# A change to a kernel

A Trainium2 kernel in raw Bass. Each change is traced through the code before it is run; then its result is given, and at the end why.

## The inputs

The reference program's inputs, by name, type and shape:

~~~text
dense_ctx: float32 [512, 16]
ids: int32 [512, 39]
tbl_0: float32 [1000, 16]
tbl_1: float32 [12500, 16]
tbl_2: float32 [1000, 16]
tbl_3: float32 [12500, 16]
tbl_4: float32 [12500, 16]
tbl_5: float32 [12500, 16]
tbl_6: float32 [125000, 16]
tbl_7: float32 [1250, 16]
tbl_8: float32 [125000, 16]
tbl_9: float32 [12500, 16]
tbl_10: float32 [1250, 16]
tbl_11: float32 [12500, 16]
tbl_12: float32 [125000, 16]
tbl_13: float32 [12500, 16]
tbl_14: float32 [1000, 16]
tbl_15: float32 [125000, 16]
tbl_16: float32 [125000, 16]
tbl_17: float32 [1000, 16]
tbl_18: float32 [1250, 16]
tbl_19: float32 [1250, 16]
tbl_20: float32 [125000, 16]
tbl_21: float32 [1000, 16]
tbl_22: float32 [125000, 16]
tbl_23: float32 [12500, 16]
tbl_24: float32 [125000, 16]
tbl_25: float32 [12500, 16]
tbl_26: float32 [1250, 16]
tbl_27: float32 [12500, 16]
tbl_28: float32 [12500, 16]
tbl_29: float32 [1000, 16]
tbl_30: float32 [1000, 16]
tbl_31: float32 [12500, 16]
tbl_32: float32 [125000, 16]
tbl_33: float32 [1000, 16]
tbl_34: float32 [1000, 16]
tbl_35: float32 [12500, 16]
tbl_36: float32 [1250, 16]
tbl_37: float32 [12500, 16]
tbl_38: float32 [125000, 16]
W_top1: float32 [272, 512]
b_top1: float32 [512]
W_top2: float32 [512, 256]
b_top2: float32 [256]
W_top3: float32 [256, 1]
L0_rec_W0: float32 [1521, 128]
L0_rec_W1: float32 [4992, 128]
~~~

## The kernel

This version passes the check below.

~~~python
from contextlib import ExitStack
import concourse.bass as bass
from concourse import mybir
F32 = mybir.dt.float32
F32R = mybir.dt.float32r
BF16 = mybir.dt.bfloat16
I32 = mybir.dt.int32
ALU = mybir.AluOpType
ACT = mybir.ActivationFunctionType
P = 128
B, NF, D, O = 512, 39, 16, 128
CTX, H1, H2 = 16, 512, 256
TILE = 128
TILES = B // TILE
PAIRS = NF * (NF + 1) // 2
KT = -(-PAIRS // P)
REM = PAIRS - (KT - 1) * P
LEAP = 32
R = 3 * NF
COLS = 512
GROUPS = TILE * D // COLS
GB = COLS // D
BB = P // D
SUB = GB // BB
MX = NF + 1
SELS = KT + 1
GS = TILES * GROUPS
M1, M2 = H1 // P, H2 // P
STEP = KT
BACK = STEP - 1
ROWS0 = 2 * NF
TURNED = R + BACK
WIN = BACK + NF + 2 * STEP
EARLY = 32
CHUNKS = 4
NR = 6
NH = 3
NL = 2
NE = 2
CH = GS * CHUNKS
def tiles_of(i):
    return (0,) if i == 0 else (2 * i - 1, 2 * i)
def right_index(c):
    return c // CHUNKS * (CHUNKS - 1) + max(c % CHUNKS - 1, 0)
def right_chunk(rc):
    return rc // (CHUNKS - 1) * CHUNKS + 1 + rc % (CHUNKS - 1)
def turns_first(q):
    return q % GROUPS == GROUPS - 1 and q < GS - 1
L2_SHARE = 6
def layer2_part(c):
    t, i = c // (GROUPS * CHUNKS) - 1, c % (GROUPS * CHUNKS) - (CHUNKS + 1)
    if t < 0 or t == TILES - 1 or i < 0:
        return None
    m0 = i * L2_SHARE
    return (t, m0, min(m0 + L2_SHARE, NF)) if m0 < NF else None
def mlp_tile(q):
    return q // GROUPS - 1 if q % GROUPS == GROUPS - 1 and q >= GROUPS else None
def turn_entries():
    tile = [[("tile", t, b) for b in range(4)] for t in range(TILES)]
    group = [[("e", q, 0)] + [("z", q, j) for j in range(SUB)] for q in range(GS)]
    out = tile[0]
    for q in range(GS):
        out = out + (tile[q // GROUPS + 1] if turns_first(q) else []) + (group[q - 1] if q else [])
    return out + group[GS - 1]
def field(m):
    return (m - BACK) % NF
def cin_tower(nc, A, out):
    ctx = ExitStack()
    with ctx:
        def sb(name, shape, dt=F32):
            return ctx.enter_context(nc.sbuf_tensor(name, shape, dt))
        def sem(name):
            return ctx.enter_context(nc.semaphore(name))
        def windows(ap, offset, *dims):
            return bass.AP(ap.tensor, ap.offset + offset, [ap.ap[0]] + [list(d) for d in dims])
        ident = sb("ident", [P, P])
        sel = sb("sel", [NF, SELS, P], BF16)
        pick = sb("pick", [NF, WIN], BF16)
        own = sb("own", [P, BB])
        onehot = sb("onehot", [P, SELS, WIN], BF16)
        wr = sb("wr", [R, KT, 2, O], F32R)
        w1 = sb("w1", [P, NF, O])
        wt1 = sb("wt1", [P, 2, H1])
        wt1_ctx = sb("wt1_ctx", [CTX, H1])
        wt2 = sb("wt2", [P, M1, H2])
        wt3 = sb("wt3", [P, M2])
        b1 = sb("b1", [P, M1])
        b2 = sb("b2", [P, M2])
        ctx_t = sb("ctx_t", [CTX, B])
        ids = sb("ids", [P, TILES, NF], I32)
        emb = sb("emb", [P, NE, NF * D])
        ext = sb("ext", [P, D, TURNED])
        turned = [sb(f"turned{p}", [TURNED, GROUPS, COLS]) for p in range(2)]
        left = [sb(f"left{p}", [R, COLS]) for p in range(NL)]
        prod0 = [sb(f"prod0{p}", [ROWS0, COLS]) for p in range(2)]
        right_all = sb("right", [P, NR * 2, COLS])
        right = [right_all[:, 2 * p:2 * p + 2, :] for p in range(NR)]
        prod_hi_all = sb("prod_hi", [P, NH * 2, COLS], F32R)
        prod_hi = [prod_hi_all[:, 2 * p:2 * p + 2, :] for p in range(NH)]
        prod_lo_all = sb("prod_lo", [P, NH * 2, COLS], F32R)
        prod_lo = [prod_lo_all[:, 2 * p:2 * p + 2, :] for p in range(NH)]
        x1t_sb = [sb(f"x1t_sb{p}", [P, COLS]) for p in range(2)]
        x1_sb = [sb(f"x1_sb{p}", [P, SUB, O]) for p in range(2)]
        diag = [sb(f"diag{p}", [P, SUB, BB, MX]) for p in range(2)]
        z_sb = [sb(f"z_sb{p}", [P, MX, TILE]) for p in range(2)]
        r2_sb = sb("r2_sb", [P, TILE])
        h1_sb = sb("h1_sb", [P, M1, TILE])
        h2_sb = sb("h2_sb", [P, M2, TILE])
        y_sb = sb("y_sb", [1, B])
        from_ctx = sb("from_ctx", [P, M1, B])
        h1_sum = sb("h1_sum", [P, M1, TILE])
        warm = sb("warm", [1, 1])
        spare = right_all[:, :, :].rearrange("p a b -> p (a b)")
        spare_hi = prod_hi_all[:, :, :].rearrange("p a b -> p (a b)")
        spare_lo = prod_lo_all[:, :, :].rearrange("p a b -> p (a b)")
        w0 = spare[:, 0:KT * O]
        w0_mirror = spare[:, KT * O:2 * KT * O]
        w0_parts = spare_hi[:, 0:2 * KT * O].rearrange("p (k h o) -> p k h o", h=2, o=O)
        place = [spare_lo[:, p * STEP * R:(p + 1) * STEP * R] for p in range(3)]
        bank = [ctx.enter_context(nc.psum_tensor(f"bank{n}", [P, 512], F32)) for n in range(8)]
        ps_x = bank[0:2]
        ps_turn = bank[2:5]
        ps_mlp = bank[5]
        ps_left = bank[6:8]
        ps_place = bank[0:7]
        ps_onehot = bank[7]
        ps_last1 = [bank[n][:, 0:TILE] for n in (6, 7, 0, 1)]
        ps_last2 = bank[2:2 + M2]
        ps_last_y = bank[4]
        turn_order = turn_entries()
        def turn_bank(*entry):
            return ps_turn[turn_order.index(entry) % 3]
        def x_bank(q):
            return ps_x[q % 2]
        s_ids = sem("s_ids")
        s_sel = sem("s_sel")
        s_ident = sem("s_ident")
        s_w0 = sem("s_w0")
        s_w1 = sem("s_w1")
        s_ctx_in = sem("s_ctx_in")
        s_wt = sem("s_wt")
        s_ps_onehot = sem("s_ps_onehot")
        s_onehot = sem("s_onehot")
        s_w0_sum = sem("s_w0_sum")
        s_w0_hi = sem("s_w0_hi")
        s_w0_lo = sem("s_w0_lo")
        s_twice = sem("s_twice")
        s_place = sem("s_place")
        s_placed = sem("s_placed")
        s_wr_a = sem("s_wr_a")
        s_wr_d = sem("s_wr_d")
        s_own = sem("s_own")
        s_ones = sem("s_ones")
        s_gather_early = [sem(f"s_gather_early{t}") for t in range(TILES)]
        s_gather = [sem(f"s_gather{t}") for t in range(TILES)]
        s_ext = sem("s_ext")
        s_turn = sem("s_turn")
        s_turned_a = sem("s_turned_a")
        s_turned_d = sem("s_turned_d")
        s_left_in = [sem(f"s_left_in{p}") for p in range(NL)]
        s_right_in = [sem(f"s_right_in{p}") for p in range(NR)]
        s_left_ps = sem("s_left_ps")
        s_prod = sem("s_prod")
        s_hi = sem("s_hi")
        s_lo = sem("s_lo")
        s_l1 = sem("s_l1")
        s_x1t = sem("s_x1t")
        s_xt = sem("s_xt")
        s_x1 = sem("s_x1")
        s_m = sem("s_m")
        s_diag = sem("s_diag")
        s_z = sem("s_z")
        s_z_sb = sem("s_z_sb")
        s_r2 = sem("s_r2")
        s_r2_sb = sem("s_r2_sb")
        s_ctx = sem("s_ctx")
        s_from_ctx = sem("s_from_ctx")
        s_h1_sum = sem("s_h1_sum")
        s_h1 = sem("s_h1")
        s_h1_sb = sem("s_h1_sb")
        s_h2 = sem("s_h2")
        s_h2_sb = sem("s_h2_sb")
        s_y = sem("s_y")
        s_y_sb = sem("s_y_sb")
        s_out = sem("s_out")
        block = ctx.enter_context(nc.Block())
        @block.sync
        def _(sp):
            sp.dma_start(ids[:, :, :], A["ids"].rearrange("(t p) f -> p t f", p=P)).then_inc(s_ids, 16)
            sp.dma_start(sel[:, :, :], A["sel"][0:NF, :, :].bitcast(BF16)).then_inc(s_sel, 16)
            for j0, j1, f0 in ((0, BACK, NF - BACK), (BACK, BACK + NF, 0), (BACK + NF, WIN, 0)):
                sp.dma_start(pick[:, j0:j1], A["sel_m"][0:NF, f0:f0 + j1 - j0].bitcast(BF16)).then_inc(s_sel, 16)
            sp.dma_start(w0, A["w0"].rearrange("p k o -> p (k o)")).then_inc(s_w0, 16)
            sp.dma_start(w0_mirror, A["w0_mirror"].rearrange("p k o -> p (k o)")).then_inc(s_w0, 16)
            sp.dma_start(ident[:, :], A["ident"]).then_inc(s_ident, 16)
            sp.dma_start(wt1_ctx[:, :], A["wt1_ctx"]).then_inc(s_ctx_in, 16)
            sp.dma_start(ctx_t[:, :], A["ctx_t"]).then_inc(s_ctx_in, 16)
            sp.dma_start(b1[:, :], A["b1"]).then_inc(s_ctx_in, 16)
            sp.dma_start(w1[:, :, :], A["w1"]).then_inc(s_w1, 16)
            sp.dma_start(wt1[:, :, :], A["wt1"]).then_inc(s_wt, 16)
            sp.dma_start(wt2[:, :, :], A["wt2"]).then_inc(s_wt, 16)
            sp.dma_start(wt3[:, :], A["wt3"]).then_inc(s_wt, 16)
            sp.dma_start(b2[:, :], A["b2"]).then_inc(s_wt, 16)
            def load_left(q):
                t, g = divmod(q, GROUPS)
                if q >= NL:
                    sp.wait_ge(s_left_ps, q - NL + 1)
                for i in range(3):
                    sp.dma_start(left[q % NL][i * NF:(i + 1) * NF, :],
                                 turned[t % 2][BACK + STEP * i:BACK + STEP * i + NF, g, :],
                                 ).then_inc(s_left_in[q % NL], 16)
            def load_right(c):
                q, i = divmod(c, CHUNKS)
                t, g = divmod(q, GROUPS)
                rc = right_index(c)
                if rc >= NR:
                    sp.wait_ge(s_lo, right_chunk(rc - NR) + 1)
                for n, k in enumerate(tiles_of(i)):
                    sp.dma_start(right[rc % NR][0:R, n, :], turned[t % 2][k:k + R, g, :]).then_inc(s_right_in[rc % NR], 16)
            for q in range(GS):
                if q % GROUPS == 0:
                    sp.wait_ge(s_turned_a, 2 * (q // GROUPS + 1))
                    sp.wait_ge(s_turned_d, 2 * (q // GROUPS + 1))
                load_left(q)
                for i in range(1, CHUNKS):
                    load_right(q * CHUNKS + i)
            sp.wait_ge(s_y_sb, TILES)
            sp.dma_start(out.rearrange("b o -> o b"), y_sb[:, :]).then_inc(s_out, 16)
            sp.wait_ge(s_out, 16)
        @block.gpsimd
        def _(pool):
            pool.wait_ge(s_ids, 16)
            for t in range(TILES):
                if t >= NE:
                    pool.wait_ge(s_ext, 3 * (t - NE + 1))
                for f in range(NF):
                    nc.gpsimd.indirect_dma_start(
                        out=emb[:, t % NE, f * D:(f + 1) * D], out_offset=None, in_=A[f"tbl_{f}"],
                        in_offset=bass.IndirectOffsetOnAxis(ap=ids[:, t, f:f + 1], axis=0),
                    ).then_inc(s_gather_early[t] if f < EARLY else s_gather[t], 16)
        def take_turned(copy, t, b):
            return copy(turned[t % 2][:, :, :].rearrange("r g (j d b) -> r d (g j) b", d=D, b=BB)[:, b * 4:(b + 1) * 4, :, :],
                        turn_bank("tile", t, b)[0:TURNED, :].rearrange("r (d n b) -> r d n b", d=4, b=BB))
        @block.scalar
        def _(act):
            def extend(t):
                if t:
                    act.wait_ge(s_turn, 4 * t)
                fields = emb[:, t % NE, :].rearrange("p (f d) -> p d f", d=D)
                thrice = ext[:, :, BACK:TURNED].rearrange("p d (i f) -> p i d f", i=3)
                for f0, f1, there in ((0, EARLY, s_gather_early[t]), (EARLY, NF, s_gather[t])):
                    act.wait_ge(there, 16 * (f1 - f0))
                    nc.scalar.copy(thrice[:, :, :, f0:f1], fields[:, :, f0:f1].unsqueeze(1).to_broadcast([P, 3, D, f1 - f0]),
                                   ).then_inc(s_ext, 1)
                nc.scalar.copy(ext[:, :, 0:BACK], fields[:, :, NF - BACK:NF]).then_inc(s_ext, 1)
            def take_turned_a(t):
                for b in (0, 2):
                    act.wait_ge(s_turn, 4 * t + b + 1)
                    take_turned(nc.scalar.copy, t, b).then_inc(s_turned_a, 1)
            def take_left(q):
                act.wait_ge(s_left_in[q % NL], 48 * (q // NL + 1))
                if q >= 2:
                    act.wait_ge(s_prod, (q - 1) * CHUNKS)
                nc.scalar.copy(ps_left[q % 2][0:R, :], left[q % NL][0:R, :]).then_inc(s_left_ps, 1)
            def split_hi(c):
                if c >= CH:
                    return
                act.wait_ge(s_prod, c + 1)
                if c >= NH:
                    act.wait_ge(s_l1, c - NH + 1)
                if c % CHUNKS == 0:
                    nc.scalar.copy(prod_hi[c % NH][0:ROWS0, 0, :], prod0[c // CHUNKS % 2][:, :]).then_inc(s_hi, 1)
                else:
                    nc.scalar.copy(prod_hi[c % NH][0:R], right[right_index(c) % NR][0:R]).then_inc(s_hi, 1)
            def take_x1t(q):
                act.wait_ge(s_l1, (q + 1) * CHUNKS)
                nc.scalar.copy(x1t_sb[q % 2][:, :], x_bank(q)[:, :]).then_inc(s_x1t, 1)
            def take_x1(q):
                act.wait_ge(s_xt, q + 1)
                nc.scalar.copy(x1_sb[q % 2][:, :, :],
                               x_bank(q)[:, :].rearrange("p (j o) -> p j o", j=SUB)).then_inc(s_x1, 1)
            def take_z(q, j):
                act.wait_ge(s_z, q * SUB + j + 1)
                t, g = divmod(q, GROUPS)
                b0 = g * GB + j * BB
                nc.scalar.copy(z_sb[t % 2][:, :, b0:b0 + BB].rearrange("n m b -> n b m"),
                               turn_bank("z", q, j)[:, 0:BB * MX].rearrange("n (b m) -> n b m", m=MX)).then_inc(s_z_sb, 1)
            def take_r2(t):
                act.wait_ge(s_r2, t + 1)
                nc.scalar.copy(r2_sb[:, :], ps_mlp[:, 0:TILE]).then_inc(s_r2_sb, 1)
            def take_h1(t):
                act.wait_ge(s_h1_sum, t + 1)
                nc.scalar.activation(h1_sb[:, :, :], h1_sum[:, :, :], ACT.Relu).then_inc(s_h1_sb, 1)
            def take_h2(t):
                act.wait_ge(s_h2, t + 1)
                for m in range(M2):
                    last = nc.scalar.activation(h2_sb[:, m, :], ps_mlp[:, m * TILE:(m + 1) * TILE], ACT.Relu,
                                                bias=b2[:, m:m + 1])
                last.then_inc(s_h2_sb, 1)
            def take_y(t):
                act.wait_ge(s_y, t + 1)
                nc.scalar.copy(y_sb[:, t * TILE:(t + 1) * TILE], ps_mlp[0:1, 0:TILE]).then_inc(s_y_sb, 1)
            act.wait_ge(s_ids, 16)
            nc.scalar.copy(warm[:, :], ids[0:1, 0, 0:1])
            act.wait_ge(s_w0_sum, 1)
            nc.scalar.copy(w0_parts[:, :, 0, :], w0.rearrange("p (k o) -> p k o", o=O)).then_inc(s_w0_hi, 1)
            act.wait_ge(s_ctx_in, 16 * 3)
            for m in range(M1):
                act.wait_ge(s_ctx, m + 1)
                nc.scalar.activation(from_ctx[:, m, :], bank[m][:, :], ACT.Identity,
                                     bias=b1[:, m:m + 1]).then_inc(s_from_ctx, 1)
            act.wait_ge(s_placed, 2 * KT)
            for k in range(0, KT, 2):
                r = ROWS0 if k == 0 else R
                nc.scalar.copy(wr[0:r, k, :, :], ps_place[k][0:r, 0:2 * O].rearrange("p (h o) -> p h o", h=2)).then_inc(s_wr_a, 1)
            extend(0)
            take_turned_a(0)
            take_left(0)
            for c in range(2):
                split_hi(c)
            act.wait_ge(s_wt, 16 * 4)
            for q in range(GS):
                for i in range(CHUNKS):
                    c = q * CHUNKS + i
                    split_hi(c + 2)
                    if q > 0:
                        if i == 0:
                            take_x1t(q - 1)
                        if i == 1:
                            take_x1(q - 1)
                    if i == 1 and q < GS - 1:
                        take_left(q + 1)
                    if q > 0:
                        if i == 3:
                            take_z(q - 1, 0)
                            take_z(q - 1, 1)
                    if q > 1 and i == 0:
                        take_z(q - 2, 2)
                        take_z(q - 2, 3)
                    if i == 0 and turns_first(q):
                        extend(q // GROUPS + 1)
                        take_turned_a(q // GROUPS + 1)
                    before = layer2_part(c - 1) if c else None
                    if before and before[2] == NF:
                        take_r2(before[0])
                    t = mlp_tile(q)
                    if t is not None and i == 2:
                        take_h1(t)
                    if t is not None and i == 3:
                        take_h2(t)
                    if q and mlp_tile(q - 1) is not None and i == 0:
                        take_y(mlp_tile(q - 1))
            take_x1t(GS - 1)
            for j in (2, 3):
                take_z(GS - 2, j)
            take_y(TILES - 2)
            take_x1(GS - 1)
            for j in range(SUB):
                take_z(GS - 1, j)
            take_r2(TILES - 1)
            for m in range(M1):
                act.wait_ge(s_h1, TILES - 1 + m + 1)
                nc.scalar.activation(h1_sb[:, m, :], ps_last1[m], ACT.Relu, bias=b1[:, m:m + 1]).then_inc(s_h1_sb, 1)
            for m in range(M2):
                act.wait_ge(s_h2, TILES - 1 + m + 1)
                nc.scalar.activation(h2_sb[:, m, :], ps_last2[m][:, 0:TILE], ACT.Relu,
                                     bias=b2[:, m:m + 1]).then_inc(s_h2_sb, 1)
            act.wait_ge(s_y, TILES)
            nc.scalar.copy(y_sb[:, B - TILE:B], ps_last_y[0:1, 0:TILE]).then_inc(s_y_sb, 1)
        @block.vector
        def _(dve):
            def take_turned_d(t):
                for b in (1, 3):
                    dve.wait_ge(s_turn, 4 * t + b + 1)
                    take_turned(nc.vector.tensor_copy, t, b).then_inc(s_turned_d, 1)
            def multiply(c):
                if c >= CH:
                    return
                q, i = divmod(c, CHUNKS)
                t, g = divmod(q, GROUPS)
                if i == 0:
                    dve.wait_ge(s_left_ps, q + 1)
                    nc.vector.tensor_tensor(prod0[q % 2][:, :], turned[t % 2][0:ROWS0, g, :], ps_left[q % 2][0:ROWS0, :],
                                            ALU.mult).then_inc(s_prod, 1)
                    return
                rc = right_index(c)
                dve.wait_ge(s_right_in[rc % NR], 32 * (rc // NR + 1))
                nc.vector.tensor_tensor(right[rc % NR][0:R], right[rc % NR][0:R],
                                        ps_left[q % 2][0:R, :].unsqueeze(1).to_broadcast([R, 2, COLS]),
                                        ALU.mult).then_inc(s_prod, 1)
            def split_lo(c):
                if c >= CH:
                    return
                dve.wait_ge(s_hi, c + 1)
                dve.wait_ge(s_prod, c + 1)
                if c % CHUNKS == 0:
                    nc.vector.tensor_tensor(prod_lo[c % NH][0:ROWS0, 0, :], prod0[c // CHUNKS % 2][:, :],
                                            prod_hi[c % NH][0:ROWS0, 0, :].bitcast(F32), ALU.subtract).then_inc(s_lo, 1)
                else:
                    nc.vector.tensor_tensor(prod_lo[c % NH][0:R], right[right_index(c) % NR][0:R],
                                            prod_hi[c % NH][0:R].bitcast(F32), ALU.subtract).then_inc(s_lo, 1)
            def spread(q, j):
                if j == 0:
                    dve.wait_ge(s_m, q + 1)
                if q >= 2:
                    dve.wait_ge(s_z, (q - 2) * SUB + j + 1)
                e_m = turn_bank("e", q, 0)[:, j * NF:(j + 1) * NF].unsqueeze(1)
                nc.vector.tensor_tensor(diag[q % 2][:, j, :, 0:NF], e_m.to_broadcast([P, BB, NF]),
                                        own[:, :].unsqueeze(2).to_broadcast([P, BB, NF]),
                                        ALU.mult).then_inc(s_diag, 1)
            def add_ctx(t):
                dve.wait_ge(s_h1, t + 1)
                nc.vector.tensor_tensor(h1_sum[:, :, :], ps_mlp[:, :].rearrange("p (m b) -> p m b", m=M1),
                                        from_ctx[:, :, t * TILE:(t + 1) * TILE], ALU.add).then_inc(s_h1_sum, 1)
            def meet(k2):
                r = P if k2 < KT - 1 else REM
                for n, (a, b) in enumerate(((0, k2 + 1), (k2 + 1, 0))):
                    e = 2 * k2 + n
                    if e >= 3:
                        dve.wait_ge(s_placed, e - 2)
                    to = place[e % 3][0:r, :]
                    last = nc.vector.tensor_tensor(to.rearrange("p (k i m) -> p k i m", k=STEP, i=3),
                                                   windows(onehot[0:r, a, :], BACK, (0, STEP), (STEP, 3), (1, NF)),
                                                   windows(ps_onehot[0:r, b * WIN:(b + 1) * WIN], 0,
                                                           (1, STEP), (0, 3), (1, NF)), ALU.mult)
                    if n:
                        last.then_inc(s_twice, 1)
                        dve.wait_ge(s_twice, k2 + 1)
                        last = nc.vector.tensor_tensor(to[:, BACK * R:BACK * R + NF], to[:, BACK * R:BACK * R + NF].bitcast(F32),
                                                       to[:, BACK * R:BACK * R + NF].bitcast(F32), ALU.subtract)
                    last.then_inc(s_place, 1)
            dve.wait_ge(s_ident, 16)
            nc.vector.tensor_reduce(own[:, :], ident[:, :].rearrange("p (d c) -> p c d", c=BB), mybir.AxisListType.X,
                                    ALU.add).then_inc(s_own, 1)
            dve.wait_ge(s_own, 1)
            for p in range(2):
                nc.vector.tensor_copy(diag[p][:, :, :, NF:MX],
                                      own[:, :].unsqueeze(1).unsqueeze(3).to_broadcast([P, SUB, BB, 1]),
                                      ).then_inc(s_ones, 1)
            dve.wait_ge(s_ps_onehot, 1)
            nc.vector.tensor_copy(onehot[:, :, :], ps_onehot[:, 0:SELS * WIN].rearrange("p (k f) -> p k f", f=WIN),
                                  ).then_inc(s_onehot, 1)
            dve.wait_ge(s_w0, 16 * 2)
            nc.vector.tensor_tensor(w0, w0, w0_mirror, ALU.add).then_inc(s_w0_sum, 1)
            dve.wait_ge(s_onehot, 1)
            meet(0)
            dve.wait_ge(s_w0_hi, 1)
            dve.wait_ge(s_w0_sum, 1)
            nc.vector.tensor_tensor(w0_parts[:, :, 1, :], w0.rearrange("p (k o) -> p k o", o=O),
                                    w0_parts[:, :, 0, :].bitcast(F32), ALU.subtract).then_inc(s_w0_lo, 1)
            for k2 in range(1, KT):
                meet(k2)
            dve.wait_ge(s_placed, 2 * KT)
            for k in range(1, KT, 2):
                nc.vector.tensor_copy(wr[:, k, :, :],
                                      ps_place[k][0:R, 0:2 * O].rearrange("p (h o) -> p h o", h=2)).then_inc(s_wr_d, 1)
            take_turned_d(0)
            dve.wait_ge(s_from_ctx, M1)
            multiply(0)
            for c in range(2):
                multiply(c + 1)
                split_lo(c)
            for q in range(GS):
                for i in range(CHUNKS):
                    c = q * CHUNKS + i
                    split_lo(c + 2)
                    if i == 0 and turns_first(q):
                        take_turned_d(q // GROUPS + 1)
                    if q > 0 and i < 2:
                        spread(q - 1, 2 * i)
                        spread(q - 1, 2 * i + 1)
                    if i == 2 and mlp_tile(q) is not None:
                        add_ctx(mlp_tile(q))
                    multiply(c + 3)
            for j in range(SUB):
                spread(GS - 1, j)
        @block.tensor
        def _(pe):
            def take_turn(*entry):
                e = turn_order.index(entry)
                if e >= 3:
                    kind, n, j = turn_order[e - 3]
                    if kind == "tile":
                        pe.wait_ge(s_turned_d if j % 2 else s_turned_a, 2 * n + j // 2 + 1)
                    elif kind == "e":
                        pe.wait_ge(s_diag, (n + 1) * SUB)
                    else:
                        pe.wait_ge(s_z_sb, n * SUB + j + 1)
                return turn_bank(*entry)
            def turn_tile(t):
                for b in range(4):
                    ps = take_turn("tile", t, b)
                    if b == 0:
                        pe.wait_ge(s_ext, 3 * (t + 1))
                    for d in range(4):
                        last = nc.tensor.transpose(ps[0:TURNED, d * TILE:(d + 1) * TILE], ext[:, b * 4 + d, :], ident[:, :])
                    last.then_inc(s_turn, 1)
            def layer1(c):
                q, i = divmod(c, CHUNKS)
                x = x_bank(q)[:, :]
                r = R if i else ROWS0
                if i == 0 and q >= 2:
                    pe.wait_ge(s_x1, q - 1)
                hi, lo = prod_hi[c % NH], prod_lo[c % NH]
                pe.wait_ge(s_hi, c + 1)
                for n, k in enumerate(tiles_of(i)):
                    nc.tensor.matmul(x, wr[0:r, k, 1, :], hi[0:r, n, :], start=(k == 0), stop=False)
                    nc.tensor.matmul(x, wr[0:r, k, 0, :], hi[0:r, n, :], start=False, stop=False)
                pe.wait_ge(s_lo, c + 1)
                for n, k in enumerate(tiles_of(i)):
                    last = nc.tensor.matmul(x, wr[0:r, k, 0, :], lo[0:r, n, :], start=False, stop=(k == KT - 1))
                last.then_inc(s_l1, 1)
            def turn_x1(q):
                pe.wait_ge(s_x1t, q + 1)
                for j in range(SUB):
                    last = nc.tensor.transpose(x_bank(q)[:, j * O:(j + 1) * O], x1t_sb[q % 2][:, j * P:(j + 1) * P],
                                               ident[:, :])
                last.then_inc(s_xt, 1)
            def turn_e(q):
                t, g = divmod(q, GROUPS)
                ps = take_turn("e", q, 0)
                for j in range(SUB):
                    last = nc.tensor.transpose(ps[:, j * NF:(j + 1) * NF], turned[t % 2][0:NF, g, j * P:(j + 1) * P],
                                               ident[0:NF, 0:NF])
                last.then_inc(s_m, 1)
            def interact(q, j):
                if j == 0:
                    pe.wait_ge(s_x1, q + 1)
                pe.wait_ge(s_diag, q * SUB + j + 1)
                nc.tensor.matmul(take_turn("z", q, j)[:, 0:BB * MX], x1_sb[q % 2][:, j, :],
                                 diag[q % 2][:, j, :, :].rearrange("p b m -> p (b m)"),
                                 start=True, stop=True).then_inc(s_z, 1)
            def layer2(t, m0, m1):
                if m0 == 0:
                    pe.wait_ge(s_z_sb, (t + 1) * (GROUPS * SUB))
                    if t:
                        pe.wait_ge(s_y_sb, t)
                for m in range(m0, m1):
                    last = nc.tensor.matmul(ps_mlp[:, 0:TILE], w1[:, field(m), :], z_sb[t % 2][:, m, :],
                                            start=(m == 0), stop=(m == NF - 1))
                if m1 == NF:
                    last.then_inc(s_r2, 1)
            def hidden1(t):
                pe.wait_ge(s_r2_sb, t + 1)
                for m in range(M1):
                    o, w = ps_mlp[:, m * TILE:(m + 1) * TILE], slice(m * P, (m + 1) * P)
                    nc.tensor.matmul(o, wt1[:, 0, w], z_sb[t % 2][:, NF, :], start=True, stop=False)
                    last = nc.tensor.matmul(o, wt1[:, 1, w], r2_sb[:, :], start=False, stop=True)
                last.then_inc(s_h1, 1)
            def hidden2(t):
                pe.wait_ge(s_h1_sb, t + 1)
                for m in range(M2):
                    for c in range(M1):
                        last = nc.tensor.matmul(ps_mlp[:, m * TILE:(m + 1) * TILE], wt2[:, c, m * P:(m + 1) * P],
                                                h1_sb[:, c, :], start=(c == 0), stop=(c == M1 - 1))
                last.then_inc(s_h2, 1)
            def output(t):
                pe.wait_ge(s_h2_sb, t + 1)
                for c in range(M2):
                    last = nc.tensor.matmul(ps_mlp[0:1, 0:TILE], wt3[:, c:c + 1], h2_sb[:, c, :],
                                            start=(c == 0), stop=(c == M2 - 1))
                last.then_inc(s_y, 1)
            pe.wait_ge(s_sel, 16 * 4)
            for k in range(SELS):
                last = nc.tensor.matmul(ps_onehot[:, k * WIN:(k + 1) * WIN], sel[:, k, :], pick[:, :],
                                        start=True, stop=True)
            last.then_inc(s_ps_onehot, 1)
            pe.wait_ge(s_ctx_in, 16 * 3)
            for m in range(M1):
                nc.tensor.matmul(bank[m][:, :], wt1_ctx[:, m * P:(m + 1) * P], ctx_t[:, :],
                                 start=True, stop=True).then_inc(s_ctx, 1)
            pe.wait_ge(s_from_ctx, M1)
            pe.wait_ge(s_w0_lo, 1)
            for e in range(2 * KT):
                k2 = e // 2
                r = P if k2 < KT - 1 else REM
                pe.wait_ge(s_place, e + 1)
                for k in range(KT):
                    rows = ROWS0 if k == 0 else R
                    last = nc.tensor.matmul(ps_place[k][0:rows, 0:2 * O], place[e % 3][0:r, k * R:k * R + rows],
                                            w0_parts[0:r, k2, :, :].rearrange("p h o -> p (h o)"),
                                            start=(e == 0), stop=(e == 2 * KT - 1))
                last.then_inc(s_placed, 1)
            pe.wait_ge(s_ident, 16)
            pe.wait_ge(s_ones, 2)
            pe.wait_ge(s_wr_a, (KT + 1) // 2)
            pe.wait_ge(s_wr_d, KT // 2)
            turn_tile(0)
            pe.wait_ge(s_w1, 16)
            pe.wait_ge(s_wt, 16 * 4)
            for q in range(GS):
                if turns_first(q):
                    turn_tile(q // GROUPS + 1)
                for i in range(CHUNKS):
                    c = q * CHUNKS + i
                    if q > 0 and i == 0:
                        turn_e(q - 1)
                    layer1(c)
                    if q > 0:
                        if i == 1:
                            turn_x1(q - 1)
                        if i >= 2:
                            interact(q - 1, 2 * i - 4)
                            interact(q - 1, 2 * i - 3)
                    part = layer2_part(c)
                    if part:
                        layer2(*part)
                    t = mlp_tile(q)
                    if t is not None:
                        if i == 1:
                            hidden1(t)
                        if i == 2:
                            hidden2(t)
                        if i == 3:
                            output(t)
            turn_e(GS - 1)
            turn_x1(GS - 1)
            t = TILES - 1
            w1_part = [slice(m * P, (m + 1) * P) for m in range(M1)]
            for m in range(M1 - 1):
                nc.tensor.matmul(ps_last1[m], wt1_ctx[:, w1_part[m]], ctx_t[:, t * TILE:B], start=True, stop=False)
            for j in range(SUB):
                interact(GS - 1, j)
            nc.tensor.matmul(ps_last1[M1 - 1], wt1_ctx[:, w1_part[M1 - 1]], ctx_t[:, t * TILE:B], start=True, stop=False)
            layer2(t, 0, NF)
            for m in range(M1):
                nc.tensor.matmul(ps_last1[m], wt1[:, 0, w1_part[m]], z_sb[t % 2][:, NF, :], start=False, stop=False)
            pe.wait_ge(s_r2_sb, TILES)
            for m in range(M1):
                nc.tensor.matmul(ps_last1[m], wt1[:, 1, w1_part[m]], r2_sb[:, :], start=False, stop=True).then_inc(s_h1, 1)
            for m in range(M2):
                for c in range(M1):
                    if m == 0:
                        pe.wait_ge(s_h1_sb, TILES - 1 + c + 1)
                    last = nc.tensor.matmul(ps_last2[m][:, 0:TILE], wt2[:, c, m * P:(m + 1) * P], h1_sb[:, c, :],
                                            start=(c == 0), stop=(c == M1 - 1))
                last.then_inc(s_h2, 1)
            for c in range(M2):
                pe.wait_ge(s_h2_sb, TILES - 1 + c + 1)
                last = nc.tensor.matmul(ps_last_y[0:1, 0:TILE], wt3[:, c:c + 1], h2_sb[:, c, :],
                                        start=(c == 0), stop=(c == M2 - 1))
            last.then_inc(s_y, 1)
_TABLES = [f"tbl_{f}" for f in range(NF)]
def _places():
    return ([[(row, k)] for k in range(KT - 1) for row in range(P)]
            + [[(row + LEAP * place, KT - 1) for place in range(3)] for row in range(REM)])
def _left(row):
    low = 3 * LEAP
    return row % LEAP if row < low else LEAP + (row - low) % (NF - LEAP)
_PAIRS = [(m, n) for n in range(NF) for m in range(n + 1)]
def _first_order():
    return {place: pair for pair, places in zip(_PAIRS, _places()) for place in places}
def _shared_order():
    room = [[] for _ in range(NF)]
    for places in _places():
        room[_left(places[0][0])].append(places)
    taken = [[] for _ in range(NF)]
    def put(pair, tried):
        for m in pair:
            if m not in tried:
                tried.add(m)
                if len(taken[m]) < len(room[m]):
                    taken[m].append(pair)
                    return True
                for other in list(taken[m]):
                    if put(other, tried):
                        taken[m].remove(other)
                        taken[m].append(pair)
                        return True
        return False
    for pair in _PAIRS:
        placed = put(pair, set())
        assert placed
    return {place: (left, n if m == left else m) for left in range(NF)
            for (m, n), places in zip(taken[left], room[left]) for place in places}
def _laid_out(inputs):
    import numpy as np
    a = {name: np.ascontiguousarray(inputs[name]) for name in ["ids"] + _TABLES}
    c = {}
    w = np.asarray(inputs["L0_rec_W0"])
    orders = {"w0": _shared_order(), "w0f": _first_order()}
    for name, order in orders.items():
        rows = np.zeros((P, KT, O), w.dtype)
        mirror = np.zeros((P, KT, O), w.dtype)
        for (row, k), (m, n) in order.items():
            rows[row, k] = w[m * NF + n]
            if m != n:
                mirror[row, k] = w[n * NF + m]
        a[name], a[name + "_mirror"] = rows, mirror
    a["w1"] = np.ascontiguousarray(np.asarray(inputs["L0_rec_W1"]).reshape(NF, O, O).transpose(1, 0, 2))
    wt1 = np.asarray(inputs["W_top1"])
    a["wt1"] = np.ascontiguousarray(wt1[:2 * O].reshape(2, P, H1).transpose(1, 0, 2))
    a["wt1_ctx"] = np.ascontiguousarray(wt1[2 * O:])
    a["wt2"] = np.ascontiguousarray(np.asarray(inputs["W_top2"]).reshape(M1, P, H2).transpose(1, 0, 2))
    a["wt3"] = np.ascontiguousarray(np.asarray(inputs["W_top3"]).reshape(M2, P).T)
    a["b1"] = np.ascontiguousarray(np.asarray(inputs["b_top1"]).reshape(M1, P).T)
    a["b2"] = np.ascontiguousarray(np.asarray(inputs["b_top2"]).reshape(M2, P).T)
    a["ctx_t"] = np.ascontiguousarray(np.asarray(inputs["dense_ctx"]).T)
    one = 0x3F80
    sel = np.zeros((R, SELS, P), np.uint16)
    sel_first = np.zeros((R, 2 * KT, P), np.uint16)
    for part in range(3):
        for row in range(P):
            sel[part * NF + _left(row), 0, row] = one
        for (row, k), pair in orders["w0"].items():
            sel[part * NF + pair[1], k + 1, row] = one
        for (row, k), pair in orders["w0f"].items():
            sel_first[part * NF + pair[1], k, row] = one
            sel_first[part * NF + pair[0], KT + k, row] = one
    c["sel"], c["sel_first"] = sel, sel_first
    sel_m = np.zeros((R, NF), np.uint16)
    for row in range(R):
        sel_m[row, row % NF] = one
    c["sel_m"] = sel_m
    own = np.zeros((P, BB), np.float32)
    own[np.arange(P), np.arange(P) // D] = 1
    c["own"] = own
    c["ident"] = np.eye(P, dtype=np.float32)
    c["ident16"] = np.eye(P, dtype=np.uint16) * one
    a.update(c)
    return a
def kernel(**inputs):
    import concourse.bacc as _bacc
    from concourse.bass_utils import run_bass_kernel_spmd as _run
    nc = _bacc.Bacc("TRN2", target_bir_lowering=False, num_devices=1)
    arrays, args = {}, {}
    for name, a in _laid_out(inputs).items():
        arrays[f"in_{name}"] = a
        args[name] = nc.dram_tensor(f"in_{name}", a.shape, mybir.dt.from_np(a.dtype), kind="ExternalInput").ap()
    y = nc.dram_tensor("out_y", (B, 1), F32, kind="ExternalOutput").ap()
    cin_tower(nc, args, y)
    return _run(nc, [arrays], core_ids=[0]).results[0]["out_y"]
~~~

## The check

Each version is built for the chip and then run in the instruction-level simulator with its race detector on. The run must end, and the outputs must be finite and agree with the reference within bounds. A version can fail by a data race, a semaphore race, a deadlock, NaN or inf, wrong values, a read of memory that it has not written, or a refusal by the build. The simulator fills memory that was never written with NaN and refuses most reads of bytes that still belong to an earlier tile.

## Change 1, to the kernel above

~~~diff
--- before.py
+++ after.py
@@ -33,8 +33,7 @@
 WIN = BACK + NF + 2 * STEP
 EARLY = 32
 CHUNKS = 4
-NR = 6
-NH = 3
+NR = 9
 NL = 2
 NE = 2
 CH = GS * CHUNKS
@@ -57,11 +56,12 @@
     return q // GROUPS - 1 if q % GROUPS == GROUPS - 1 and q >= GROUPS else None
 def turn_entries():
     tile = [[("tile", t, b) for b in range(4)] for t in range(TILES)]
-    group = [[("e", q, 0)] + [("z", q, j) for j in range(SUB)] for q in range(GS)]
+    e = [[("e", q, 0)] for q in range(GS)]
+    z = [[("z", q, j) for j in range(SUB)] for q in range(GS)]
     out = tile[0]
     for q in range(GS):
-        out = out + (tile[q // GROUPS + 1] if turns_first(q) else []) + (group[q - 1] if q else [])
-    return out + group[GS - 1]
+        out = out + (tile[q // GROUPS + 1] if turns_first(q) else []) + (z[q - 1] if q else []) + e[q]
+    return out + z[GS - 1]
 def field(m):
     return (m - BACK) % NF
 def cin_tower(nc, A, out):
@@ -78,7 +78,7 @@
         pick = sb("pick", [NF, WIN], BF16)
         own = sb("own", [P, BB])
         onehot = sb("onehot", [P, SELS, WIN], BF16)
-        wr = sb("wr", [R, KT, 2, O], F32R)
+        wr = sb("wr", [R, KT, O])
         w1 = sb("w1", [P, NF, O])
         wt1 = sb("wt1", [P, 2, H1])
         wt1_ctx = sb("wt1_ctx", [CTX, H1])
@@ -95,11 +95,6 @@
         prod0 = [sb(f"prod0{p}", [ROWS0, COLS]) for p in range(2)]
         right_all = sb("right", [P, NR * 2, COLS])
         right = [right_all[:, 2 * p:2 * p + 2, :] for p in range(NR)]
-        prod_hi_all = sb("prod_hi", [P, NH * 2, COLS], F32R)
-        prod_hi = [prod_hi_all[:, 2 * p:2 * p + 2, :] for p in range(NH)]
-        prod_lo_all = sb("prod_lo", [P, NH * 2, COLS], F32R)
-        prod_lo = [prod_lo_all[:, 2 * p:2 * p + 2, :] for p in range(NH)]
-        x1t_sb = [sb(f"x1t_sb{p}", [P, COLS]) for p in range(2)]
         x1_sb = [sb(f"x1_sb{p}", [P, SUB, O]) for p in range(2)]
         diag = [sb(f"diag{p}", [P, SUB, BB, MX]) for p in range(2)]
         z_sb = [sb(f"z_sb{p}", [P, MX, TILE]) for p in range(2)]
@@ -111,12 +106,11 @@
         h1_sum = sb("h1_sum", [P, M1, TILE])
         warm = sb("warm", [1, 1])
         spare = right_all[:, :, :].rearrange("p a b -> p (a b)")
-        spare_hi = prod_hi_all[:, :, :].rearrange("p a b -> p (a b)")
-        spare_lo = prod_lo_all[:, :, :].rearrange("p a b -> p (a b)")
         w0 = spare[:, 0:KT * O]
         w0_mirror = spare[:, KT * O:2 * KT * O]
-        w0_parts = spare_hi[:, 0:2 * KT * O].rearrange("p (k h o) -> p k h o", h=2, o=O)
-        place = [spare_lo[:, p * STEP * R:(p + 1) * STEP * R] for p in range(3)]
+        w0_parts = sb("w0_parts", [P, KT, 2, O], F32R)
+        place_all = sb("place", [P, 3, STEP * R], F32R)
+        place = [place_all[:, p, :] for p in range(3)]
         bank = [ctx.enter_context(nc.psum_tensor(f"bank{n}", [P, 512], F32)) for n in range(8)]
         ps_x = bank[0:2]
         ps_turn = bank[2:5]
@@ -161,11 +155,7 @@
         s_right_in = [sem(f"s_right_in{p}") for p in range(NR)]
         s_left_ps = sem("s_left_ps")
         s_prod = sem("s_prod")
-        s_hi = sem("s_hi")
-        s_lo = sem("s_lo")
         s_l1 = sem("s_l1")
-        s_x1t = sem("s_x1t")
-        s_xt = sem("s_xt")
         s_x1 = sem("s_x1")
         s_m = sem("s_m")
         s_diag = sem("s_diag")
@@ -214,7 +204,7 @@
                 t, g = divmod(q, GROUPS)
                 rc = right_index(c)
                 if rc >= NR:
-                    sp.wait_ge(s_lo, right_chunk(rc - NR) + 1)
+                    sp.wait_ge(s_l1, right_chunk(rc - NR) + 1)
                 for n, k in enumerate(tiles_of(i)):
                     sp.dma_start(right[rc % NR][0:R, n, :], turned[t % 2][k:k + R, g, :]).then_inc(s_right_in[rc % NR], 16)
             for q in range(GS):
@@ -262,21 +252,8 @@
                 if q >= 2:
                     act.wait_ge(s_prod, (q - 1) * CHUNKS)
                 nc.scalar.copy(ps_left[q % 2][0:R, :], left[q % NL][0:R, :]).then_inc(s_left_ps, 1)
-            def split_hi(c):
-                if c >= CH:
-                    return
-                act.wait_ge(s_prod, c + 1)
-                if c >= NH:
-                    act.wait_ge(s_l1, c - NH + 1)
-                if c % CHUNKS == 0:
-                    nc.scalar.copy(prod_hi[c % NH][0:ROWS0, 0, :], prod0[c // CHUNKS % 2][:, :]).then_inc(s_hi, 1)
-                else:
-                    nc.scalar.copy(prod_hi[c % NH][0:R], right[right_index(c) % NR][0:R]).then_inc(s_hi, 1)
-            def take_x1t(q):
+            def take_x1(q):
                 act.wait_ge(s_l1, (q + 1) * CHUNKS)
-                nc.scalar.copy(x1t_sb[q % 2][:, :], x_bank(q)[:, :]).then_inc(s_x1t, 1)
-            def take_x1(q):
-                act.wait_ge(s_xt, q + 1)
                 nc.scalar.copy(x1_sb[q % 2][:, :, :],
                                x_bank(q)[:, :].rearrange("p (j o) -> p j o", j=SUB)).then_inc(s_x1, 1)
             def take_z(q, j):
@@ -310,36 +287,27 @@
                 nc.scalar.activation(from_ctx[:, m, :], bank[m][:, :], ACT.Identity,
                                      bias=b1[:, m:m + 1]).then_inc(s_from_ctx, 1)
             act.wait_ge(s_placed, 2 * KT)
-            for k in range(0, KT, 2):
-                r = ROWS0 if k == 0 else R
-                nc.scalar.copy(wr[0:r, k, :, :], ps_place[k][0:r, 0:2 * O].rearrange("p (h o) -> p h o", h=2)).then_inc(s_wr_a, 1)
+            for k in range(KT):
+                r = R if k else ROWS0
+                nc.scalar.copy(wr[0:r, k, :], ps_place[k][0:r, 0:O]).then_inc(s_wr_a, 1)
             extend(0)
             take_turned_a(0)
             take_left(0)
-            for c in range(2):
-                split_hi(c)
             act.wait_ge(s_wt, 16 * 4)
             for q in range(GS):
                 for i in range(CHUNKS):
                     c = q * CHUNKS + i
-                    split_hi(c + 2)
                     if q > 0:
                         if i == 0:
-                            take_x1t(q - 1)
-                        if i == 1:
                             take_x1(q - 1)
-                    if i == 1 and q < GS - 1:
-                        take_left(q + 1)
-                    if q > 0:
-                        if i == 3:
-                            take_z(q - 1, 0)
-                            take_z(q - 1, 1)
-                    if q > 1 and i == 0:
-                        take_z(q - 2, 2)
-                        take_z(q - 2, 3)
                     if i == 0 and turns_first(q):
                         extend(q // GROUPS + 1)
                         take_turned_a(q // GROUPS + 1)
+                    if i == 1 and q < GS - 1:
+                        take_left(q + 1)
+                    if q > 0 and 1 <= i < 3:
+                        take_z(q - 1, 2 * i - 2)
+                        take_z(q - 1, 2 * i - 1)
                     before = layer2_part(c - 1) if c else None
                     if before and before[2] == NF:
                         take_r2(before[0])
@@ -350,11 +318,8 @@
                         take_h2(t)
                     if q and mlp_tile(q - 1) is not None and i == 0:
                         take_y(mlp_tile(q - 1))
-            take_x1t(GS - 1)
-            for j in (2, 3):
-                take_z(GS - 2, j)
+            take_x1(GS - 1)
             take_y(TILES - 2)
-            take_x1(GS - 1)
             for j in range(SUB):
                 take_z(GS - 1, j)
             take_r2(TILES - 1)
@@ -380,6 +345,8 @@
                 t, g = divmod(q, GROUPS)
                 if i == 0:
                     dve.wait_ge(s_left_ps, q + 1)
+                    if q >= 2:
+                        dve.wait_ge(s_l1, (q - 2) * CHUNKS + 1)
                     nc.vector.tensor_tensor(prod0[q % 2][:, :], turned[t % 2][0:ROWS0, g, :], ps_left[q % 2][0:ROWS0, :],
                                             ALU.mult).then_inc(s_prod, 1)
                     return
@@ -388,17 +355,6 @@
                 nc.vector.tensor_tensor(right[rc % NR][0:R], right[rc % NR][0:R],
                                         ps_left[q % 2][0:R, :].unsqueeze(1).to_broadcast([R, 2, COLS]),
                                         ALU.mult).then_inc(s_prod, 1)
-            def split_lo(c):
-                if c >= CH:
-                    return
-                dve.wait_ge(s_hi, c + 1)
-                dve.wait_ge(s_prod, c + 1)
-                if c % CHUNKS == 0:
-                    nc.vector.tensor_tensor(prod_lo[c % NH][0:ROWS0, 0, :], prod0[c // CHUNKS % 2][:, :],
-                                            prod_hi[c % NH][0:ROWS0, 0, :].bitcast(F32), ALU.subtract).then_inc(s_lo, 1)
-                else:
-                    nc.vector.tensor_tensor(prod_lo[c % NH][0:R], right[right_index(c) % NR][0:R],
-                                            prod_hi[c % NH][0:R].bitcast(F32), ALU.subtract).then_inc(s_lo, 1)
             def spread(q, j):
                 if j == 0:
                     dve.wait_ge(s_m, q + 1)
@@ -451,24 +407,22 @@
             for k2 in range(1, KT):
                 meet(k2)
             dve.wait_ge(s_placed, 2 * KT)
-            for k in range(1, KT, 2):
-                nc.vector.tensor_copy(wr[:, k, :, :],
-                                      ps_place[k][0:R, 0:2 * O].rearrange("p (h o) -> p h o", h=2)).then_inc(s_wr_d, 1)
+            for k in range(KT):
+                r = R if k else ROWS0
+                dve.wait_ge(s_wr_a, k + 1)
+                nc.vector.tensor_tensor(wr[0:r, k, :], wr[0:r, k, :], ps_place[k][0:r, O:2 * O], ALU.add).then_inc(s_wr_d, 1)
             take_turned_d(0)
             dve.wait_ge(s_from_ctx, M1)
-            multiply(0)
-            for c in range(2):
-                multiply(c + 1)
-                split_lo(c)
+            for c in range(3):
+                multiply(c)
             for q in range(GS):
                 for i in range(CHUNKS):
                     c = q * CHUNKS + i
-                    split_lo(c + 2)
                     if i == 0 and turns_first(q):
                         take_turned_d(q // GROUPS + 1)
-                    if q > 0 and i < 2:
-                        spread(q - 1, 2 * i)
-                        spread(q - 1, 2 * i + 1)
+                    if q > 0 and i == 0:
+                        for j in range(SUB):
+                            spread(q - 1, j)
                     if i == 2 and mlp_tile(q) is not None:
                         add_ctx(mlp_tile(q))
                     multiply(c + 3)
@@ -497,25 +451,17 @@
                     last.then_inc(s_turn, 1)
             def layer1(c):
                 q, i = divmod(c, CHUNKS)
-                x = x_bank(q)[:, :]
+                x = x_bank(q)
                 r = R if i else ROWS0
                 if i == 0 and q >= 2:
                     pe.wait_ge(s_x1, q - 1)
-                hi, lo = prod_hi[c % NH], prod_lo[c % NH]
-                pe.wait_ge(s_hi, c + 1)
+                pe.wait_ge(s_prod, c + 1)
                 for n, k in enumerate(tiles_of(i)):
-                    nc.tensor.matmul(x, wr[0:r, k, 1, :], hi[0:r, n, :], start=(k == 0), stop=False)
-                    nc.tensor.matmul(x, wr[0:r, k, 0, :], hi[0:r, n, :], start=False, stop=False)
-                pe.wait_ge(s_lo, c + 1)
-                for n, k in enumerate(tiles_of(i)):
-                    last = nc.tensor.matmul(x, wr[0:r, k, 0, :], lo[0:r, n, :], start=False, stop=(k == KT - 1))
+                    prod = right[right_index(c) % NR][0:r, n, :] if i else prod0[q % 2][:, :]
+                    for j in range(SUB):
+                        last = nc.tensor.matmul(x[:, j * O:(j + 1) * O], prod[:, j * P:(j + 1) * P], wr[0:r, k, :],
+                                                start=(k == 0 and j == 0), stop=(k == KT - 1 and j == SUB - 1))
                 last.then_inc(s_l1, 1)
-            def turn_x1(q):
-                pe.wait_ge(s_x1t, q + 1)
-                for j in range(SUB):
-                    last = nc.tensor.transpose(x_bank(q)[:, j * O:(j + 1) * O], x1t_sb[q % 2][:, j * P:(j + 1) * P],
-                                               ident[:, :])
-                last.then_inc(s_xt, 1)
             def turn_e(q):
                 t, g = divmod(q, GROUPS)
                 ps = take_turn("e", q, 0)
@@ -583,8 +529,7 @@
                 last.then_inc(s_placed, 1)
             pe.wait_ge(s_ident, 16)
             pe.wait_ge(s_ones, 2)
-            pe.wait_ge(s_wr_a, (KT + 1) // 2)
-            pe.wait_ge(s_wr_d, KT // 2)
+            pe.wait_ge(s_wr_d, KT)
             turn_tile(0)
             pe.wait_ge(s_w1, 16)
             pe.wait_ge(s_wt, 16 * 4)
@@ -593,15 +538,12 @@
                     turn_tile(q // GROUPS + 1)
                 for i in range(CHUNKS):
                     c = q * CHUNKS + i
-                    if q > 0 and i == 0:
-                        turn_e(q - 1)
                     layer1(c)
-                    if q > 0:
-                        if i == 1:
-                            turn_x1(q - 1)
-                        if i >= 2:
-                            interact(q - 1, 2 * i - 4)
-                            interact(q - 1, 2 * i - 3)
+                    if q > 0 and 1 <= i < 3:
+                        interact(q - 1, 2 * i - 2)
+                        interact(q - 1, 2 * i - 1)
+                    if i == 3:
+                        turn_e(q)
                     part = layer2_part(c)
                     if part:
                         layer2(*part)
@@ -613,8 +555,6 @@
                             hidden2(t)
                         if i == 3:
                             output(t)
-            turn_e(GS - 1)
-            turn_x1(GS - 1)
             t = TILES - 1
             w1_part = [slice(m * P, (m + 1) * P) for m in range(M1)]
             for m in range(M1 - 1):
~~~

### Trace

1. The diff in order.
 - NR 6→9, and NH is gone.
 - `turn_entries` puts e(q) after z(q-1), and the rotation over `ps_turn` (banks 2-4) changes with it.
 - `wr` becomes F32 [R, KT, O].
 - `prod_hi`, `prod_lo` and `x1t_sb` go. `w0_parts` and `place` become tensors of their own.
 - s_hi, s_lo, s_x1t and s_xt go. The right loads wait on s_l1.
 - ScalarE loses the hi split and x1t, reads x1 straight from the x bank, takes all four z of q-1 at i=1,2, and copies every `wr` hi part.
 - VectorE adds the lo part into `wr`, gains an s_l1 wait for `prod0`, loses `split_lo`, and does all four spreads at i=0 after `take_turned_d`.
 - TensorE swaps the operands in `layer1`, drops `turn_x1`, and moves `turn_e(q)` to i=3.

2. Constants: KT=7, R=117, ROWS0=78, GROUPS=4, SUB=4, GS=16, CHUNKS=4. SBUF: `right` is 9·4096=36864 bytes, `wr` 3584, `w0_parts` 7168, `place` 9828, against 24576+7168+24576+4096 before for `right`, `wr`, the split buffers and x1t. The new sizes sum to 57444 and the old ones to 60416, so the total shrinks.

3. Is `wr` complete and ordered? ScalarE writes `wr[0:r, k, :]` from columns 0:128 of bank k. VectorE waits `s_wr_a >= k+1`, then adds columns 128:256 of the same bank. It has one PSUM input and one SBUF input, and bank k is not read by both engines at once. TensorE waits `s_wr_d >= 7`, which implies all seven ScalarE copies. Rows 78..116 of k=0 stay unwritten, and `layer1` uses r=ROWS0 there.

4. Do the swapped matmuls accumulate correctly? `prod[:, j*P:(j+1)*P]` has r rows × 128 columns as stationary, and `wr[0:r, k, :]` has r × 128 as moving; both are F32. The output is 128 samples × O, the form that `x1_sb` needs without a transpose. start is set only at k=0, j=0. The Trainium skill's PSUM page states that this clears the bits of the whole 2 KiB bank, so j=1..3 at k=0 overwrite and later k add. The four column ranges are disjoint.

5. Could a product be overwritten early? `multiply(4q)` for q>=2 waits `s_l1 >= (q-2)*4+1`, the count after TensorE's chunk 4(q-2), so `prod0[q%2]` is free. A right load with rc>=9 waits for s_l1 of `right_chunk(rc-9)`, whose slot is the same rc%9. For rc=9 (chunk 13) that is chunk 1, value 2. The w0 bytes lie in right slots 0 and 1, and their last readers precede s_w0_lo, hence the first turn and the first load. Closed.

6. Does the x bank hold? `layer1` at q=2, i=0 waits `s_x1 >= 1`, from `take_x1(0)` at ScalarE's q=1, which waits `s_l1 >= 4`. At q=1 ScalarE reads bank 0 while TensorE writes bank 1. No collision.

7. Does the new turn order match TensorE's issue order? The list gives: tile0 = 0..3; e0 = 4; z0 = 5..8; e1 = 9; z1 = 10..13; e2 = 14; tile1 = 15..18; z2 = 19..22; e3 = 23. TensorE issues `turn_tile(0)`, e0 at q=0 i=3, z0 at q=1 i=1,2, e1 at i=3, and so on, with `turn_tile(1)` at the top of q=3. The orders agree, and the end z15 agrees as well.

8. Can the first waits be met? e0 (4) follows entry 1, s_turned_d>=1. z(0,2) (7) follows e0: `s_diag >= 4`, from `spread(0,*)` at VectorE's q=1 i=0, which needs s_m>=1 from q=0 i=3. VectorE has issued multiply(3) by then, so TensorE reaches that `turn_e`. e1 (9) follows z(0,1), `s_z_sb >= 2`, taken at q=1 i=1. z(1,2) (12) follows e1, `s_diag >= 8`, given at VectorE's q=2 i=0. All are met.

9. What does `turn_tile(1)` need at q=3? b=0 is entry 15 and follows 12 = z(1,2), s_z_sb>=7. b=1 is entry 16 and follows 13 = z(1,3), s_z_sb>=8. ScalarE gives both at q=2 i=2, and `extend(1)` waits only s_turn>=4. b=2 is entry 17 and follows 14 = e(2): `pe.wait_ge(s_diag, (n + 1) * SUB)` is s_diag>=12.

10. Who brings s_diag to 12? `spread(2, 3)`, at VectorE's q=3 i=0. In the same iteration the lines before it are `if i == 0 and turns_first(q): take_turned_d(q // GROUPS + 1)`. That is `take_turned_d(1)`: b=1 waits s_turn>=6 and b=3 waits s_turn>=8. Before them s_diag stands at 8 from spreads 0 and 1.

11. State there: TensorE has finished tile1 b=0 and b=1, so s_turn=6. It then waits for s_diag>=12 before the transposes of b=2. VectorE passes its wait at 6, copies b=1, then waits for s_turn>=8, which needs b=2 and b=3. The spreads of q=2 stand behind that wait in VectorE's own stream. Neither can advance. ScalarE waits for s_turn>=7 in `take_turned_a(1)`, and SP starves later.

12. Could anything else raise s_diag? Only `spread` increments it. In the old order e(2) came after tile1, so tile1 never waited on it; the old tile waits pointed at z entries or earlier tile entries. The new order with the unchanged VectorE order makes the cycle, on every schedule.

13. The remaining place: `x1_sb[0]` is rewritten by `take_x1(2)` after s_l1>=12, past interact(0) in TensorE's order. That closes. Nothing earlier than q=3 was found to fail: the new operands are legal and the accesses are ordered. The forecast is a circular wait between TensorE at tile 1's third turn and VectorE's `take_turned_d(1)`, certain and met first.

Verdict before the run: it deadlocks (chance of passing: 3 in 100).

### Result

The version deadlocked.

~~~text
DeadlockException: Deadlock detected!
simulate(): machine quiescent with 23 timeline(s) still parked — deadlock:
  Core 0: PE waits for DVE, DVE waits for PE.
  Core 0: PE is stuck at I-1734 (Matmult, kernel.py:450): s_diag (Sem147) is 8 and must be
~~~

## Trying a fix

Steps 9 to 12 found this: PE's Matmult is the transpose of tile 1's third turn, and s_diag stands at 8 where 12 is needed; the message is cut before that number. The repair must let `spread(2, 3)` precede `take_turned_d(1)`, likewise at q=7 and q=11.

~~~diff
--- before.py
+++ after.py
@@ -419,9 +419,9 @@
                 for i in range(CHUNKS):
                     c = q * CHUNKS + i
-                    if i == 0 and turns_first(q):
-                        take_turned_d(q // GROUPS + 1)
                     if q > 0 and i == 0:
                         for j in range(SUB):
                             spread(q - 1, j)
+                    if i == 0 and turns_first(q):
+                        take_turned_d(q // GROUPS + 1)
                     if i == 2 and mlp_tile(q) is not None:
                         add_ctx(mlp_tile(q))
~~~

At q=3 the spreads need s_m>=3 and s_z up to 4, both given by TensorE before `turn_tile(1)`. They raise s_diag to 12, so b=2 and b=3 can run; q=7 and q=11 repeat this. No count or buffer size changes. The last group's turns and the reuse of banks 0, 1, 6 and 7 also close in the code. The remaining risk is a fault after q=3 that the deadlock hid. Chance of passing: 92 in 100.

The patched version passed the check.

The pass confirms the forecast in the simulator: with the spreads first, tile 1's turns complete, and no later fault appeared at q=7 or q=11, where the same lines run (the patched version was not run on a chip). The patch cures the cycle with no added wait or count and keeps the whole change. It gives up the chance for VectorE to copy b=1 before the spreads. The sentence that the repair must let `spread(2, 3)` precede `take_turned_d(1)` is too strict: it is enough that `spread(2, 3)` precedes the wait of b=3, since b=0 and b=1 do not need the spreads. No other place needs mending.

## Why change 1 failed

The rule comes from the code: a wait on a rotation's earlier entry cannot close a cycle where the engine that frees that entry does not wait first, directly or through another engine, for the entry being issued or for anything that the issuing engine does after it. Here TensorE was issuing b=2 of tile 1, and VectorE waited for b=3, which comes after it. In the passing kernel each later tile came directly after a z group, so its b=0 to b=2 waited on ScalarE's z copies and b=3 on its own b=0. A chip would be harmed too (not run): the Trainium skill's page on debugging hangs names an unsatisfiable set of semaphore waits as a cause.

The trace in hindsight. The trace's forecast was right, and steps 9 to 12 decided it. One detail of step 4 is false: the 128 output rows of a j block are 16 values of d times 8 samples (D times BB), not 128 samples. Step 9 is false where it says that `extend(1)` waits only for s_turn>=4: it also waits for `s_gather_early[1]` and `s_gather[1]`. The gathers of tile 1 wait only for s_ids, so they can complete. Neither detail touches the verdict. The recount agrees on the entry indices, the semaphore values and the SBUF sums of 57444 against 60416 bytes. The pass of the patched version supports steps 3 to 8 and 13 in the simulator: the operand swap, the `wr` sum and the s_l1 waits produced no failure there.

To carry over. When entries of a shared PSUM rotation are reordered, recompute which entry lies one rotation back for each kind. Then check that the engine that frees that entry does not first wait, directly or through another engine, for the entry being issued or for later work of the issuing engine.
